# A change to a kernel

A Trainium2 kernel in raw Bass. Each change is traced through the code before it is run; then its result is given, and at the end why.

## The inputs

From the reference program:

~~~python
kernel_name = 'mk_adj_preln_d2_adj_r2_2d683a'
_drawn_inputs = setup_inputs
def setup_inputs(seed: int=0):
    np.random.seed(seed)
    _w = jnp.asarray
    def _rec_inputs():
        import jax
        import jax.numpy as jnp
        _gk = jax.random.key(seed)
        x = -0.000929 + 1 * jax.random.normal(jax.random.fold_in(_gk, 1), (4096, 128), jnp.float32)
        _a = jax.random.bernoulli(jax.random.fold_in(_gk, 2), 0.00390625, (4096, 4096))
        adj = _a.astype(jnp.int32)
        return (x, adj)
    x, adj = _rec_inputs()
    def _L0_gnn_setup():
        import jax
        import jax.numpy as jnp
        import numpy as np
        from jax import lax
        N = 4096
        F = 128
        CHUNK = 64
        key = jax.random.key(seed)
        kx, ka = jax.random.split(key)
        X = jax.random.normal(kx, (N, F), dtype=jnp.float32)
        adj = jax.random.randint(ka, (N, N), 0, 2, dtype=jnp.int32)
        return {'X': X, 'adj': adj}
    _L0_gnn_all = _L0_gnn_setup()
    _L0_gnn_in = {k: v for k, v in _L0_gnn_all.items() if k in ()}
    del _L0_gnn_all
    def _L1_gnn_setup():
        import jax, jax.numpy as jnp
        import numpy as np
        NEG_INF = -9000000000000000.0
        ALPHA = 0.2
        key = jax.random.key(seed)
        k1, k2, k3, k4 = jax.random.split(key, 4)
        N, F_IN, H, D = (4096, 128, 4, 32)
        h = jax.random.normal(k1, (N, F_IN), dtype=jnp.float32)
        adj = jax.random.randint(k2, (N, N), 0, 2, dtype=jnp.int32)
        W = jax.random.normal(k3, (F_IN, H * D), dtype=jnp.float32) * (1.0 / np.sqrt(F_IN))
        a = jax.random.normal(k4, (1, H, 2 * D), dtype=jnp.float32)
        return {'h': h, 'adj': adj, 'W': W, 'a': a}
    _L1_gnn_all = _L1_gnn_setup()
    _L1_gnn_in = {k: v for k, v in _L1_gnn_all.items() if k in ('W', 'a')}
    del _L1_gnn_all
    return {'x': x, 'adj': adj, 'L1_gnn_W': _L1_gnn_in['W'], 'L1_gnn_a': _L1_gnn_in['a']}
def setup_inputs(seed=0):
    import zlib
    import numpy as np
    out = dict(_drawn_inputs(seed))
    spreads = {}
    factors = {}
    for name, (base, spread) in spreads.items():
        noise = np.random.default_rng([zlib.crc32(name.encode()), seed]).standard_normal(out[name].shape)
        drawn = base * np.exp(spread * noise) if base else spread * noise
        out[name] = jnp.asarray(drawn.astype(out[name].dtype))
    for name, factor in factors.items():
        out[name] = (out[name] * factor).astype(out[name].dtype)
    return out
~~~

## The kernel

This version passes the check below. Parts that the changes do not touch are left out, as marked.

~~~python
import numpy as np
import concourse.bass as bass
from concourse import mybir
from contextlib import ExitStack
F32 = mybir.dt.float32
BF16 = mybir.dt.bfloat16
I32 = mybir.dt.int32
ALU = mybir.AluOpType
ACT = mybir.ActivationFunctionType
AX = mybir.AxisListType
P = 128
ROUNDS = 4
# ... lines 13 to 18 stand in the diff
def emit(nc, x_dram, adj_dram, w_dram, a_dram, out_dram):
    N, F = x_dram.shape
    H, D2 = a_dram.shape[1], a_dram.shape[2]
    D = D2 // 2
    NC = N // P
    GW = 512
    NG = N // GW
    GB = GW // P
    E = F + 2 * H
# ... lines 28 to 33 stand in the diff
        return ctx.enter_context(nc.semaphore(name))
    with ctx:
        def sb(name, shape, dt, where=ctx):
            return where.enter_context(nc.sbuf_tensor(name, shape, dt))
        banks = [ctx.enter_context(nc.psum_tensor(f"bank{i}", [P, 512], F32)) for i in range(8)]
        ident = sb("ident", [P, P], F32)
        xs = sb("xs", [P, NC, F], F32)
        w_ext = sb("w_ext", [P, E], F32)
        acc = sb("acc", [P, N], F32)
        stats = sb("stats", [P, NC, 6], F32)
        mv = sb("mv", [P, NC, 2], F32)
        rstd = sb("rstd", [P, NC], F32)
        epst = sb("epst", [P, 1], F32)
        def layernorm_relu(vec, link, h, sqrt_in_ready, sqrt_done, count):
            for b in range(NC):
                last = nc.vector.bn_stats(stats[:, b, :], xs[:, b, :])
            link(last)
            for b in range(NC):
                last = nc.vector.bn_aggr(mv[:, b, :], stats[:, b, :])
            link(last)
            nc.vector.tensor_scalar(rstd[:], mv[:, :, 1], EPS, None, ALU.add).then_inc(sqrt_in_ready, 1)
            link(nc.vector.tensor_tensor(h[:], xs[:], mv[:, :, 0:1].to_broadcast([P, NC, F]), ALU.subtract))
            vec.wait_ge(sqrt_done, count)
# ... lines 57 to 59 left out
        def linker(vec, s):
            count = [0]
            def link(ins):
                count[0] += 1
                ins.then_inc(s, 1)
                vec.wait_ge(s, count[0])
            return link
        first = ExitStack()
        with first:
# ... lines 69 to 85 left out
                    def _(sp):
                        sp.dma_start(xs[:], x_view).then_inc(x_in, 16)
                        sp.dma_start(w_ext[:, 0:F], w_dram).then_inc(w_in, 16)
                        for s in range(2):
                            sp.dma_start(adjs[s][:], adj_chunks[s]).then_inc(adj_in[s], 16)
                        sp.wait_ge(a_zero, 1)
                        for k in range(2):
                            for hd in range(H):
                                sp.dma_start(a_diag[hd * D:(hd + 1) * D, k * H + hd:k * H + hd + 1],
                                             a_dram[0, hd, k * D:(k + 1) * D].unsqueeze(1)).then_inc(a_in, 16)
# ... lines 96 to 111 left out
                    def _(act):
                        act.wait_ge(wt_ps, 1)
                        nc.scalar.copy(wt[:], banks[0][:, 0:P]).then_inc(wt_sb, 1)
                        act.wait_ge(wa_ps, 1)
                        nc.scalar.copy(w_ext[:, F:E], banks[1][:, 0:2 * H]).then_inc(wa_sb, 1)
                        act.wait_ge(var_ready, 1)
                        nc.scalar.activation(rstd[:], rstd[:], ACT.Sqrt).then_inc(sqrt_done, 1)
                        act.wait_ge(wa_sb, 1)
                    @block.tensor
                    def _(pe):
                        pe.wait_ge(ident_built, 1)
                        pe.wait_ge(w_in, 16)
                        nc.tensor.transpose(banks[0][:, 0:P], w_ext[:, 0:F], ident[:]).then_inc(wt_ps, 1)
                        pe.wait_ge(wt_sb, 1)
                        pe.wait_ge(a_in, 16 * 2 * H)
                        nc.tensor.matmul(banks[1][:, 0:2 * H], wt[:], a_diag[:], start=True, stop=True).then_inc(wa_ps, 1)
                    @block.vector
                    def _(vec):
                        link = linker(vec, vec0)
                        link(nc.vector.memset(acc[:], 0.0))
                        vec.wait_ge(x_in, 16)
                        layernorm_relu(vec, link, h, var_ready, sqrt_done, 1)
                        for k in range(2):
                            link(nc.vector.tensor_copy(hparts[:, :, k, :], h[:]))
                            if k == 0:
                                link(nc.vector.tensor_tensor(h[:], h[:], hparts[:, :, k, :], ALU.subtract))
                        link(nc.vector.tensor_tensor(hparts[:, :, 2, :], h[:], hparts[:, :, 1, :], ALU.subtract))
            scope = ExitStack()
            with scope:
                adj16 = [sb(f"adj16_{i}", [P, GW], BF16, scope) for i in range(2)]
                mask_t = [sb(f"mask_t{i}", [P, N], BF16, scope) for i in range(2)]
                code = [sb(f"code{i}", [P, N], BF16, scope) for i in range(2)]
                hcur = [sb(f"hcur{i}", [P, 3, F], BF16, scope) for i in range(2)]
                pick = [[sb(f"pick{i}_{r}", [P, GW], BF16, scope) for r in range(ROUNDS)] for i in range(2)]
                opick = [sb(f"opick{g}", [P, GW], BF16, scope) for g in range(NG)]
                last_row = [sb(f"last_row{i}", [P, N // P], BF16, scope) for i in range(2)]
                rowmax = sb("rowmax", [P, 1], F32, scope)
                allmax = sb("allmax", [P, 1], F32, scope)
                top = [sb(f"top{i}", [1, 1], I32, scope) for i in range(2)]
                want = sb("want", [P, 1], F32, scope)
                adj16_ready = sem("adj16_ready")
                turned = sem("turned")
                mask_ready = sem("mask_ready")
                coded = sem("coded")
                code_ready = sem("code_ready")
# ... lines 157 to 162 stand in the diff
                last_in = [sem(f"last_in{i}") for i in range(2)]
                rowmax_ready, allmax_ready, top_ready = sem("rowmax_ready"), sem("allmax_ready"), sem("top_ready")
                o_pick, o_gathered, o_maxed, want_set = sem("o_pick"), sem("o_gathered"), sem("o_maxed"), sem("want_set")
                turn_ps = [banks[i][:, 0:GW // 2].bitcast(BF16) for i in range(2)]
                code_ps = [banks[2 + i] for i in range(2)]
                gath_ps = [banks[4 + r] for r in range(ROUNDS)]
                chunk = lambda t, s: 2 * t + s
                with nc.Block() as block:
                    @block.sync
                    def _(sp):
                        def serve(c, s, t, load):
# ... lines 174 to 179 stand in the diff
                        with sp.Fori(0, NC // 2 - 1) as t:
                            for s in range(2):
# ... lines 182 to 187 stand in the diff
                            u = NG * c + g
                            b = g % 2
                            if g == 0:
                                act.wait_ge(adj_in[s], 16 * (t + 1))
                            if reuse or g >= 2:
# ... lines 193 to 198 stand in the diff
                                act.wait_ge(chunk_done, c - 1)
                            nc.scalar.copy(code[s][:, g * GW:(g + 1) * GW], code_ps[b][:]).then_inc(code_ready, 1)
                            if g == 0:
                                nc.scalar.copy(hcur[s][:], hparts[:, bass.ts(c, 1), :, :] if not isinstance(c, int)
                                               else hparts[:, c:c + 1, :, :]).then_inc(hcur_ready, 1)
# ... lines 204 to 206 left out
                        with act.Fori(1, NC // 2) as t:
# ... lines 208 to 211 left out
                    def _(pe):
                        n_over = pe.alloc_register("pe_over")
                        pe.reg_mov(n_over, 0)
                        def front(c, s, g, reuse):
# ... lines 216 to 218 left out
                            if reuse or g >= 2:
                                pe.wait_ge(mask_ready, u - 1)
                            for k in range(GB):
                                last = nc.tensor.transpose(turn_ps[b][:, k * P:(k + 1) * P],
                                                           adj16[b][:, k * P:(k + 1) * P], ident16[:])
                            last.then_inc(turned, 1)
                            pe.wait_ge(mask_ready, u + 1)
                            if reuse or g >= 2:
                                pe.wait_ge(code_ready, u - 1)
# ... lines 228 to 241 left out
                        def more_rounds(c, s):
                            hold(pe, top_ready, c + 1, pe_passed)
                            high = pe.value_load(top[s][0:1, 0:1], min_val=0, max_val=2 * P)
                            with pe.If(high >= 2 * ROUNDS + 1):
                                hold(pe, maxed, ROUNDS * NG * (c + 1), pe_passed)
                                with pe.Fori(2 * ROUNDS + 1, high + 1, 2):
                                    before = pe.snap(n_over)
                                    for g in range(NG):
# ... lines 250 to 252 left out
                                        for k in range(3):
                                            last = nc.tensor.matmul(gath_ps[g % 4][:], hcur[s][:, k, :], opick[g][:],
                                                                    start=(k == 0), stop=(k == 2))
                                        last.then_inc(o_gathered, 1)
                                    pe.wait_ge(o_maxed, before + NG)
                                    pe.reg_add(n_over, n_over, NG)
                        def body(c, s, reuse, more):
                            for g in range(NG):
                                if more:
                                    front(c + 1, 1 - s, g, True)
                                gather(c, s, g, reuse)
                            more_rounds(c, s)
                        for g in range(NG):
                            front(0, 0, g, False)
                        body(0, 0, False, True)
                        body(1, 1, True, True)
                        with pe.Fori(1, NC // 2 - 1) as t:
                            for s in range(2):
                                body(chunk(t, s), s, True, True)
                        body(NC - 2, 0, True, True)
# ... lines 273 to 304 stand in the diff
                                nc.vector.tensor_reduce(rowmax[:], last_row[s][:], AX.X, ALU.max).then_inc(rowmax_ready, 1)
                            if g == 7:
# ... lines 307 to 317 stand in the diff
                                vec.reg_add(n_want, n_want, 1)
                                nc.vector.memset(want[:], float(2 * ROUNDS + 1)).then_inc(want_set, 1)
                                with vec.Fori(2 * ROUNDS + 1, high + 1, 2):
                                    before = vec.snap(n_over)
                                    turn = vec.snap(n_want)
                                    vec.wait_ge(want_set, turn)
                                    for g in range(NG):
                                        nc.vector.tensor_scalar(opick[g][:], code[s][:, g * GW:(g + 1) * GW],
                                                                want[:, 0:1], None, ALU.is_equal).then_inc(o_pick, 1)
                                    for g in range(NG):
                                        vec.wait_ge(o_gathered, before + g + 1)
                                        view = acc[:, g * GW:(g + 1) * GW]
                                        nc.vector.tensor_tensor(view, gath_ps[g % 4][:], view, ALU.max).then_inc(o_maxed, 1)
                                    vec.wait_ge(o_maxed, before + NG)
                                    vec.reg_add(n_over, n_over, NG)
                                    nc.vector.tensor_scalar(want[:], want[:], 2.0, None, ALU.add).then_inc(want_set, 1)
# ... lines 334 to 347 stand in the diff
            h2t = acc
            scope = ExitStack()
            with scope:
                h2 = sb("h2", [P, NC, F], F32, scope)
                x1_ps, x1_done, h2_ready, h2t_ps, h2t_done = (sem("x1_ps"), sem("x1_done"), sem("h2_ready"),
                                                              sem("h2t_ps"), sem("h2t_done"))
                vec2, var2_ready, sqrt2_done, wh_ps, wh_done = (sem("vec2"), sem("var2_ready"), sem("sqrt2_done"),
                                                                sem("wh_ps"), sem("wh_done"))
                NW = NC // 2
                with nc.Block() as block:
                    @block.tensor
                    def _(pe):
                        for g in range(NG):
                            if g >= 4:
                                pe.wait_ge(x1_done, g - 3)
                            for k in range(GB):
                                b = GB * g + k
                                last = nc.tensor.transpose(banks[g % 4][:, k * P:(k + 1) * P], acc[:, b * P:(b + 1) * P],
                                                           ident[:])
                            last.then_inc(x1_ps, 1)
                        pe.wait_ge(h2_ready, 1)
                        for g in range(NG):
# ... lines 370 to 374 left out
                            last.then_inc(h2t_ps, 1)
                        for w in range(NW):
                            pe.wait_ge(h2t_done, (2 * w) // GB + 1)
                            if w >= 4:
                                pe.wait_ge(wh_done, w - 3)
                            for k in range(2):
                                c = 2 * w + k
                                last = nc.tensor.matmul(banks[w % 4][:, k * E:(k + 1) * E], h2t[:, c * P:(c + 1) * P],
                                                        w_ext[:], start=True, stop=True)
                            last.then_inc(wh_ps, 1)
                    @block.vector
                    def _(vec):
                        link = linker(vec, vec2)
                        for g in range(NG):
                            vec.wait_ge(x1_ps, g + 1)
                            view = xs[:, GB * g:GB * (g + 1), :]
                            nc.vector.tensor_tensor(view, banks[g % 4][:].rearrange("p (b f) -> p b f", f=F), view,
                                                    ALU.add).then_inc(x1_done, 1)
                        vec.wait_ge(x1_done, NG)
                        layernorm_relu(vec, link, h2, var2_ready, sqrt2_done, 1)
                        vec.sem_inc(h2_ready, 1)
                    @block.scalar
                    def _(act):
                        act.wait_ge(var2_ready, 1)
                        nc.scalar.activation(rstd[:], rstd[:], ACT.Sqrt).then_inc(sqrt2_done, 1)
                        for g in range(NG):
                            act.wait_ge(h2t_ps, g + 1)
                            nc.scalar.copy(h2t[:, g * GW:(g + 1) * GW], banks[4 + g % 4][:]).then_inc(h2t_done, 1)
                        for w in range(NW):
                            act.wait_ge(wh_ps, w + 1)
# ... lines 405 to 411 stand in the diff
    adj_rows, out_rows = v["adj_rows"], v["out_rows"]
    scope = ExitStack()
    with scope:
        wrep = sb("wrep", [P, H, P], F32, scope)
        drow = sb("drow", [P, H, N], F32, scope)
        arow = sb("arow", [P, N], I32, scope)
        keep = sb("keep", [P, N], F32, scope)
        fill = sb("fill", [P, N], F32, scope)
        e = sb("e", [P, N], F32, scope)
# ... lines 421 to 426 left out
        neg = sb("neg", [P, F], F32, scope)
        wrep_ready, drow_ps, drow_done = sem("wrep_ready"), sem("drow_ps"), sem("drow_done")
        arow_in, arow_free, e_ready, p_ready, p_ps, p_evac, pv, vec3, s_elu, elu_exp, o_ready, stored = (
            sem(n) for n in ("arow_in", "arow_free", "e_ready", "p_ready", "p_ps", "p_evac", "pv", "vec3", "s_elu",
                             "elu_exp", "o_ready", "stored"))
        VL = 3 + 6 * H + 3
        with nc.Block() as block:
            @block.sync
            def _(sp):
                with sp.Fori(0, NC) as b:
                    sp.wait_ge(arow_free, b + 1)
                    sp.dma_start(arow[:], adj_rows[b]).then_inc(arow_in, 16)
                    sp.wait_ge(o_ready, b + 1)
                    sp.dma_start(out_rows[b], o[:]).then_inc(stored, 16)
                sp.wait_ge(stored, 16 * NC)
# ... lines 442 to 494 left out
                    def link(ins):
                        count[0] += 1
                        ins.then_inc(vec3, 1)
                        vec.wait_ge(vec3, VL * b + count[0])
# ... lines 499 to 542 left out
~~~

## The check

Each version is built for the chip and then run in the instruction-level simulator with its race detector on. The run must end, and the outputs must be finite and agree with the reference within bounds. A version can fail by a data race, a semaphore race, a deadlock, NaN or inf, wrong values, a read of memory that it has not written, or a refusal by the build. The simulator fills memory that was never written with NaN and refuses most reads of bytes that still belong to an earlier tile.

## Change 1, to the kernel above

~~~diff
--- before.py
+++ after.py
@@ -13,6 +13,8 @@
 EPS = 1e-5
 ALPHA = 0.2
 NEG_INF = 9000000000000000.0
+SPREAD = 60.0
+LARGEST = 1e6
 def hold(engine, semaphore, value, passed):
     engine.wait_ge(semaphore, value)
     engine.sem_inc(passed, 1)
@@ -28,6 +30,8 @@
     adj_chunks = adj_dram.rearrange("(b p) (c j) -> c p b j", p=P, j=P)
     adj_rows = adj_dram.rearrange("(b p) j -> b p j", p=P)
     x_view = x_dram.rearrange("(b p) f -> p b f", p=P)
+    mask_dram = nc.dram_tensor("mask_t_dram", (N, N), BF16, kind="Internal").ap()
+    mask_rows = mask_dram.rearrange("(c p) i -> c p i", p=P)
     out_rows = out_dram.rearrange("(b p) f -> b p f", p=P)
     ctx = ExitStack()
     def sem(name):
@@ -157,6 +161,7 @@
                 hcur_ready = sem("hcur_ready")
                 pick_ready = sem("pick_ready")
                 gathered = sem("gathered")
+                mask_out = [sem(f"mask_out{i}") for i in range(2)]
                 pool_passed, pe_passed, vec_passed = sem("pool_passed"), sem("pe_passed"), sem("vec_passed")
                 maxed = sem("maxed")
                 chunk_done = sem("chunk_done")
@@ -174,6 +179,8 @@
                             if load:
                                 sp.wait_ge(adj16_ready, NG * (c + 1))
                                 sp.dma_start(adjs[s][:], adj_chunks[c + 2]).then_inc(adj_in[s], 16)
+                            sp.wait_ge(mask_ready, NG * (c + 1))
+                            sp.dma_start(mask_rows[c], mask_t[s][:]).then_inc(mask_out[s], 16)
                             sp.wait_ge(code_ready, NG * (c + 1))
                             sp.dma_start(last_row[s][:], code[s][P - 1:P, :]
                                          ).then_inc(last_in[s], 16)
@@ -182,6 +189,8 @@
                                 serve(chunk(t, s), s, t, True)
                         for s in range(2):
                             serve(NC - 2 + s, s, NC // 2 - 1, False)
+                        for s in range(2):
+                            sp.wait_ge(mask_out[s], 16 * (NC // 2))
                     @block.scalar
                     def _(act):
                         def front(c, s, t, g, reuse):
@@ -193,6 +202,8 @@
                                 act.wait_ge(turned, u - 1)
                             nc.scalar.copy(adj16[b][:], adjs[s][:, GB * g:GB * (g + 1), :]).then_inc(adj16_ready, 1)
                             act.wait_ge(turned, u + 1)
+                            if reuse and g == 0:
+                                act.wait_ge(mask_out[s], 16 * t)
                             nc.scalar.copy(mask_t[s][:, g * GW:(g + 1) * GW], turn_ps[b]).then_inc(mask_ready, 1)
                             act.wait_ge(coded, u + 1)
                             if reuse and g == 0:
@@ -273,32 +284,22 @@
                         body(NC - 1, 1, True, False)
                     @block.gpsimd
                     def _(pool):
-                        def picks(c, s, g, reuse):
-                            u = NG * c + g
-                            if reuse or g >= 2:
-                                pool.wait_ge(gathered, ROUNDS * (u - 1))
-                            hold(pool, code_ready, u + 1, pool_passed)
-                            for r in range(ROUNDS):
-                                nc.gpsimd.tensor_scalar(pick[g % 2][r][:], code[s][:, g * GW:(g + 1) * GW],
-                                                        float(2 * r + 1), None, ALU.is_equal).then_inc(pick_ready, 1)
-                            if g == 5:
-                                hold(pool, rowmax_ready, c + 1, pool_passed)
-                                nc.gpsimd.partition_all_reduce(allmax[:], rowmax[:], P, bass.bass_isa.ReduceOp.max
-                                                               ).then_inc(allmax_ready, 1)
-                        for s in range(2):
-                            for g in range(NG):
-                                picks(s, s, g, s == 1)
-                        with pool.Fori(1, NC // 2) as t:
-                            for s in range(2):
-                                for g in range(NG):
-                                    picks(chunk(t, s), s, g, True)
+                        with pool.Fori(0, NC) as c:
+                            hold(pool, rowmax_ready, c + 1, pool_passed)
+                            nc.gpsimd.partition_all_reduce(allmax[:], rowmax[:], P, bass.bass_isa.ReduceOp.max
+                                                           ).then_inc(allmax_ready, 1)
                     @block.vector
                     def _(vec):
                         n_over = vec.alloc_register("vec_over")
                         vec.reg_mov(n_over, 0)
                         n_want = vec.alloc_register("vec_want")
                         vec.reg_mov(n_want, 0)
-                        def maxima(c, s, t, g):
+                        def pick_one(c, s, g, r):
+                            if r == 0:
+                                vec.wait_ge(code_ready, NG * c + g + 1)
+                            nc.vector.tensor_scalar(pick[g % 2][r][:], code[s][:, g * GW:(g + 1) * GW],
+                                                    float(2 * r + 1), None, ALU.is_equal).then_inc(pick_ready, 1)
+                        def maxima(c, s, t, g, nxt):
                             u = NG * c + g
                             if g == 2:
                                 vec.wait_ge(last_in[s], 16 * (t + 1))
@@ -307,11 +308,15 @@
                                 vec.wait_ge(allmax_ready, c + 1)
                                 nc.vector.tensor_copy(top[s][:], allmax[0:1, :]).then_inc(top_ready, 1)
                             for r in range(ROUNDS):
+                                if nxt is not None:
+                                    pick_one(*nxt, r)
+                                if r >= 1:
+                                    vec.wait_ge(maxed, ROUNDS * u + r)
                                 vec.wait_ge(gathered, ROUNDS * u + r + 1)
                                 view = acc[:, g * GW:(g + 1) * GW]
                                 nc.vector.tensor_tensor(view, gath_ps[r][:], view, ALU.max).then_inc(maxed, 1)
-                                vec.wait_ge(maxed, ROUNDS * u + r + 1)
                         def more_rounds(c, s):
+                            vec.wait_ge(maxed, ROUNDS * NG * (c + 1))
                             hold(vec, top_ready, c + 1, vec_passed)
                             high = vec.value_load(top[s][0:1, 0:1], min_val=0, max_val=2 * P)
                             with vec.If(high >= 2 * ROUNDS + 1):
@@ -334,14 +339,19 @@
                                     vec.reg_add(n_want, n_want, 1)
                                 turn = vec.snap(n_want)
                                 hold(vec, want_set, turn, vec_passed)
-                        def body(c, s, t):
+                        def body(c, s, t, more=True):
                             for g in range(NG):
-                                maxima(c, s, t, g)
+                                nxt = (c, s, g + 1) if g < NG - 1 else (c + 1, 1 - s, 0) if more else None
+                                maxima(c, s, t, g, nxt)
                             more_rounds(c, s)
                             vec.sem_inc(chunk_done, 1)
-                        with vec.Fori(0, NC // 2) as t:
+                        for r in range(ROUNDS):
+                            pick_one(0, 0, 0, r)
+                        with vec.Fori(0, NC // 2 - 1) as t:
                             for s in range(2):
                                 body(chunk(t, s), s, t)
+                        body(NC - 2, 0, NC // 2 - 1)
+                        body(NC - 1, 1, NC // 2 - 1, False)
         second = ExitStack()
         with second:
             wh = sb("wh", [P, NC, E], F32, second)
@@ -405,7 +415,370 @@
                             nc.scalar.copy(wh[:, 2 * w:2 * w + 2, :],
                                            banks[w % 4][:, 0:2 * E].rearrange("p (k e) -> p k e", e=E)).then_inc(wh_done, 1)
                         act.wait_ge(wh_done, NW)
-            general_attention(nc, sem, sb, banks, locals())
+            gmax = sb("gmax", [P, 2 * H], F32, second)
+            flag = sb("flag", [P, 1], I32, second)
+            scope = ExitStack()
+            with scope:
+                lmax = sb("lmax", [P, 2 * H], F32, scope)
+                test = sb("test", [P, 3], F32, scope)
+                spread = sb("spread", [P, H], F32, scope)
+                vec4, lmax_ready, gmax_ready = sem("vec4"), sem("lmax_ready"), sem("gmax_ready")
+                with nc.Block() as block:
+                    @block.gpsimd
+                    def _(pool):
+                        pool.wait_ge(lmax_ready, 1)
+                        nc.gpsimd.partition_all_reduce(gmax[:], lmax[:], P, bass.bass_isa.ReduceOp.max).then_inc(gmax_ready, 1)
+                    @block.vector
+                    def _(vec):
+                        link = linker(vec, vec4)
+                        dst = wh[:, :, F + H:E].rearrange("p c h -> p h c")
+                        link(nc.vector.tensor_reduce(lmax[:, 0:H], dst, AX.X, ALU.max))
+                        link(nc.vector.tensor_reduce(lmax[:, H:2 * H], dst, AX.X, ALU.min, negate=True))
+                        vec.sem_inc(lmax_ready, 1)
+                        vec.wait_ge(gmax_ready, 1)
+                        link(nc.vector.tensor_tensor(spread[:], gmax[:, 0:H], gmax[:, H:2 * H], ALU.add))
+                        link(nc.vector.tensor_reduce(test[:, 0:1], spread[:], AX.X, ALU.max))
+                        link(nc.vector.tensor_reduce(test[:, 1:2], gmax[:], AX.X, ALU.max))
+                        link(nc.vector.tensor_scalar(test[:, 0:1], test[:, 0:1], SPREAD, None, ALU.is_le))
+                        link(nc.vector.tensor_scalar(test[:, 1:2], test[:, 1:2], LARGEST, None, ALU.is_le))
+                        link(nc.vector.tensor_tensor(flag[:], test[:, 0:1], test[:, 1:2], ALU.mult))
+            narrow = nc.values_load(flag[0:1, 0:1], min_val=0, max_val=1)
+            v = dict(locals())
+            with nc.If(narrow == 1):
+                factored_attention(nc, sem, sb, banks, v)
+            with nc.Else():
+                general_attention(nc, sem, sb, banks, v)
+def factored_attention(nc, sem, sb, banks, v):
+    N, F, H, D, NC, NG, GW, GB, E = (v[k] for k in ("N", "F", "H", "D", "NC", "NG", "GW", "GB", "E"))
+    wh, h2t, xs, w_ext, gmax = v["wh"], v["h2t"], v["xs"], v["w_ext"], v["gmax"]
+    mask_dram, out_dram = v["mask_dram"], v["out_dram"]
+    NP = H // 2
+    C1 = D + 1
+    C3 = 3 * C1
+    CG = 2 * C3
+    CM = 2 * C3 + 2
+    CV = 4 * C3 + 2
+    OB = (0, 3 * C3 + 2)
+    OD = (C3, 2 * C3 + 2)
+    OG = (0, 2 * C3 + 2)
+    PIECE = 8
+    NPC = NC // PIECE
+    NGB = 8
+    BIG = float(2 ** 30)
+    out_view = out_dram.rearrange("(b p) f -> p b f", p=P)
+    mask_view = mask_dram.rearrange("(c p) i -> p c i", p=P)
+    scope = ExitStack()
+    with scope:
+        vals = sb("vals", [P, NC * NP, CV], BF16, scope)
+        dcol = sb("dcol", [P, NC, H], F32, scope)
+        ndcol = sb("ndcol", [P, NC, H], F32, scope)
+        dbig = sb("dbig", [P, NC, H], F32, scope)
+        amul = sb("amul", [P, NC, H], F32, scope)
+        cmul = sb("cmul", [P, NC, H], F32, scope)
+        mean = sb("mean", [P, F], F32, scope)
+        wrep = sb("wrep2", [P, H, P], F32, scope)
+        prep = ExitStack()
+        with prep:
+            part = sb("part", [P, NC * NP, 2, C1], F32, prep)
+            bexp = sb("bexp", [P, NC, H], F32, prep)
+            dexp = sb("dexp", [P, NC, H], F32, prep)
+            z0 = sb("z0", [P, NC, H], F32, prep)
+            z5 = sb("z5", [P, NC, H], F32, prep)
+            zm = sb("zm", [P, NC, H], F32, prep)
+            ones = sb("ones", [P, P], F32, prep)
+            vec5, exp_in, exp_out, ones_ready, mean_ps, mean_done = (sem(n) for n in ("vec5", "exp_in", "exp_out",
+                                                                     "ones_ready", "mean_ps", "mean_done"))
+            full, high_done, rest_ready, mid_done, ones_col = (sem(n) for n in ("full", "high_done", "rest_ready", "mid_done", "ones_col"))
+            with nc.Block() as block:
+                @block.tensor
+                def _(pe):
+                    pe.wait_ge(ones_ready, 1)
+                    for c in range(NC):
+                        last = nc.tensor.matmul(banks[0][:, 0:F], ones[:], wh[:, c, 0:F], start=(c == 0), stop=(c == NC - 1))
+                    last.then_inc(mean_ps, 1)
+                @block.gpsimd
+                def _(pool):
+                    nc.gpsimd.memset(ones[:], 1.0).then_inc(ones_ready, 1)
+                    nc.gpsimd.memset(vals[:, :, OD[0] + C3:OD[0] + C3 + 1], 1.0).then_inc(ones_col, 1)
+                    nc.gpsimd.memset(vals[:, :, OD[0] + C3 + 1:OD[0] + C3 + 2], 0.0).then_inc(ones_col, 1)
+                    pool.wait_ge(ones_col, 2)
+                @block.scalar
+                def _(act):
+                    for n, t in enumerate((bexp, dexp, amul, cmul)):
+                        act.wait_ge(exp_in, n + 1)
+                        nc.scalar.activation(t[:], t[:], ACT.Exp).then_inc(exp_out, 1)
+                    act.wait_ge(mean_ps, 1)
+                    nc.scalar.mul(mean[:], banks[0][:, 0:F], 1.0 / N).then_inc(mean_done, 1)
+                    for q, off in enumerate((OB, OD)):
+                        act.wait_ge(full, q + 1)
+                        for k in range(2):
+                            nc.scalar.copy(vals[:, :, off[k]:off[k] + C1], part[:, :, k, :]).then_inc(high_done, 1)
+                        for k in range(2):
+                            act.wait_ge(rest_ready, 2 * q + k + 1)
+                            nc.scalar.copy(vals[:, :, off[k] + C1:off[k] + 2 * C1], part[:, :, k, :]).then_inc(mid_done, 1)
+                    act.wait_ge(mean_done, 1)
+                @block.vector
+                def _(vec):
+                    count = [0]
+                    def link(ins):
+                        count[0] += 1
+                        ins.then_inc(vec5, 1)
+                        vec.wait_ge(vec5, count[0])
+                    dmax = gmax[:, 0:H].unsqueeze(1).to_broadcast([P, NC, H])
+                    link(nc.vector.tensor_copy(dcol[:], wh[:, :, F + H:E]))
+                    link(nc.vector.tensor_tensor(bexp[:], dcol[:], dmax, ALU.subtract))
+                    link(nc.vector.tensor_scalar(dexp[:], bexp[:], ALPHA, None, ALU.mult))
+                    vec.sem_inc(exp_in, 2)
+                    link(nc.vector.tensor_scalar(ndcol[:], dcol[:], -1.0, None, ALU.mult))
+                    link(nc.vector.tensor_scalar(dbig[:], dcol[:], BIG, None, ALU.mult))
+                    link(nc.vector.tensor_tensor(z0[:], wh[:, :, F:F + H], dmax, ALU.add))
+                    link(nc.vector.tensor_scalar(z5[:], z0[:], ALPHA, None, ALU.mult))
+                    link(nc.vector.tensor_tensor(zm[:], z0[:], z5[:], ALU.max))
+                    link(nc.vector.tensor_tensor(amul[:], z0[:], zm[:], ALU.subtract))
+                    link(nc.vector.tensor_tensor(cmul[:], z5[:], zm[:], ALU.subtract))
+                    vec.sem_inc(exp_in, 2)
+                    link(nc.vector.tensor_copy(wrep[:], w_ext[:, F:F + H].unsqueeze(2).to_broadcast([P, H, P])))
+                    for q, (t, off) in enumerate(((bexp, OB), (dexp, OD))):
+                        vec.wait_ge(exp_out, q + 1)
+                        heads = part[:].rearrange("p (c a) k e -> p c (a k) e", c=NC)
+                        link(nc.vector.tensor_tensor(heads[:, :, :, 0:D], wh[:, :, 0:F].rearrange("p c (h e) -> p c h e", h=H),
+                                                     t[:].unsqueeze(3).to_broadcast([P, NC, H, D]), ALU.mult))
+                        link(nc.vector.tensor_copy(heads[:, :, :, D:C1], t[:].unsqueeze(3)))
+                        vec.sem_inc(full, 1)
+                        for k in range(2):
+                            vec.wait_ge(high_done, 2 * q + k + 1)
+                            link(nc.vector.tensor_tensor(part[:, :, k, :], part[:, :, k, :], vals[:, :, off[k]:off[k] + C1],
+                                                         ALU.subtract))
+                            vec.sem_inc(rest_ready, 1)
+                        for k in range(2):
+                            vec.wait_ge(mid_done, 2 * q + k + 1)
+                            link(nc.vector.tensor_tensor(vals[:, :, off[k] + 2 * C1:off[k] + C3], part[:, :, k, :],
+                                                         vals[:, :, off[k] + C1:off[k] + 2 * C1], ALU.subtract))
+        mask = sb("mask", [P, NC, GW], BF16, scope)
+        srow = sb("srow", [P, H, GW], F32, scope)
+        step = [sb(f"step{i}", [P, GW], BF16, scope) for i in range(4)]
+        hmat = [sb(f"hmat{i}", [P, GW], BF16, scope) for i in range(NGB)]
+        own = sb("own", [P, GB, 2 * CG], F32, scope)
+        all_ = sb("all", [P, GB, CM], F32, scope)
+        bsum = sb("bsum", [P, GB, 2, C1], F32, scope)
+        dsum = sb("dsum", [P, GB, 2, C3], F32, scope)
+        inv = sb("inv", [P, GB, 2], F32, scope)
+        empty = sb("empty", [P, GB], F32, scope)
+        o = sb("o2", [P, GB, F], F32, scope)
+        neg = sb("neg2", [P, GB, F], F32, scope)
+        mask_in = [sem(f"mask_in{i}") for i in range(NPC)]
+        piece_free = [sem(f"piece_free{i}") for i in range(NPC - 1)]
+        srow_ps, srow_ready = sem("srow_ps"), sem("srow_ready")
+        step_ready = sem("step_ready")
+        hmat_ready, hmat_free = sem("hmat_ready"), sem("hmat_free")
+        swept, cleared, fin_free = sem("swept"), sem("cleared"), sem("fin_free")
+        den_ready, inv_ready, chain, gpass = sem("den_ready"), sem("inv_ready"), sem("chain"), sem("gpass")
+        neg_ready, neg_exp, o_ready, o_out = sem("neg_ready"), sem("neg_exp"), sem("o_ready2"), sem("o_out")
+        vpass, apass, ppass = sem("vpass"), sem("apass"), sem("ppass")
+        U = 2 * NC
+        def by_act(c, k):
+            return k == 1
+        with nc.Block() as block:
+            @block.sync
+            def _(sp):
+                def load(g, p):
+                    sp.dma_start(mask[:, p * PIECE:(p + 1) * PIECE, :],
+                                 mask_view[:, p * PIECE:(p + 1) * PIECE, bass.ts(g, GW)]).then_inc(mask_in[p], 16)
+                for p in range(NPC):
+                    load(0, p)
+                with sp.Fori(1, NG) as g:
+                    for p in range(NPC):
+                        if p < NPC - 1:
+                            sp.wait_ge(piece_free[p], g)
+                        else:
+                            sp.wait_ge(swept, NP * g)
+                        load(g, p)
+                    sp.wait_ge(o_ready, g)
+                    sp.dma_start(out_view[:, bass.ts(g - 1, GB), :], o[:]).then_inc(o_out, 16)
+                sp.wait_ge(o_ready, NG)
+                sp.dma_start(out_view[:, (NG - 1) * GB:NG * GB, :], o[:]).then_inc(o_out, 16)
+                sp.wait_ge(o_out, 16 * NG)
+            @block.tensor
+            def _(pe):
+                def rows(g, a, static=False):
+                    for k in range(2):
+                        src = h2t[:, g * GW:(g + 1) * GW] if static else h2t[:, bass.ts(g, GW)]
+                        nc.tensor.matmul(banks[6 + k][:], wrep[:, 2 * a + k, :], src, start=True, stop=True).then_inc(srow_ps, 1)
+                def sweep(g, a, s, ahead):
+                    for c in range(NC):
+                        for k in range(2):
+                            pe.wait_ge(hmat_ready, U * s + 2 * c + k + 1)
+                            m = hmat[(2 * c + k) % NGB]
+                            for b in range(GB):
+                                if c == 0 and k == 0:
+                                    pe.wait_ge(cleared, 6 * s + b + 1)
+                                last = nc.tensor.matmul(banks[b][:, k * CG:(k + 1) * CG], m[:, b * P:(b + 1) * P],
+                                                        vals[:, NP * c + a, OG[k]:OG[k] + CG], start=(c == 0 and k == 0),
+                                                        stop=(c == NC - 1), skip_group_check=True)
+                            last.then_inc(hmat_free, 1)
+                        for b in range(GB):
+                            if c == 0 and b % 2 == 0:
+                                pe.wait_ge(cleared, 6 * s + 4 + b // 2 + 1)
+                            last = nc.tensor.matmul(banks[4 + b // 2][:, b % 2 * CM:(b % 2 + 1) * CM],
+                                                    mask[:, c, b * P:(b + 1) * P], vals[:, NP * c + a, OD[0]:OD[0] + CM],
+                                                    start=(c == 0 and b % 2 == 0), stop=(c == NC - 1), skip_group_check=True)
+                        if c == NC - 1:
+                            last.then_inc(swept, 1)
+                        elif a == NP - 1 and c % PIECE == PIECE - 1:
+                            last.then_inc(piece_free[c // PIECE], 1)
+                        if c == 20:
+                            ahead()
+                for a in range(NP):
+                    rows(0, a, True)
+                    pe.wait_ge(srow_ready, 2 * (a + 1))
+                with pe.Fori(0, NG - 1) as g:
+                    sweep(g, 0, 2 * g, lambda: None)
+                    def both():
+                        pe.wait_ge(srow_ready, 2 * NP * (g + 1))
+                        rows(g + 1, 0)
+                    sweep(g, 1, 2 * g + 1, both)
+                    pe.wait_ge(srow_ready, 2 * NP * (g + 1) + 2)
+                    rows(g + 1, 1)
+                sweep(NG - 1, 0, 2 * (NG - 1), lambda: None)
+                sweep(NG - 1, 1, 2 * (NG - 1) + 1, lambda: None)
+            @block.scalar
+            def _(act):
+                act.sem_inc(cleared, 6)
+                def rows(g, a, s, first=False):
+                    for k in range(2):
+                        act.wait_ge(srow_ps, 2 * s + k + 1)
+                        if k == 0 and not first:
+                            act.wait_ge(hmat_ready, U * (s - 1))
+                        nc.scalar.copy(srow[:, 2 * a + k, :], banks[6 + k][:]).then_inc(srow_ready, 1)
+                def steps(s, a, c, k, first):
+                    if not first or c >= 4:
+                        act.wait_ge(hmat_ready, U * s + 2 * c - 6)
+                    nc.scalar.activation(step[c % 4][:], srow[:, 2 * a + k, :], ACT.Relu, bias=dbig[:, c, 2 * a + k:2 * a + k + 1],
+                                         scale=BIG).then_inc(step_ready, 1)
+                def clear(s):
+                    act.wait_ge(fin_free, s + 1)
+                    hold(act, swept, s + 1, apass)
+                    for b in range(GB):
+                        nc.scalar.copy(own[:, b, :], banks[b][:, 0:2 * CG]).then_inc(cleared, 1)
+                    for b in range(2):
+                        nc.scalar.copy(all_[:, 2 * b:2 * b + 2, :],
+                                       banks[4 + b][:, 0:2 * CM].rearrange("p (b e) -> p b e", e=CM)).then_inc(cleared, 1)
+                def sweep(g, a, s, first=False):
+                    for c in range(NC):
+                        if c == 3 and not first:
+                            clear(s - 1)
+                        steps(s, a, c, 1, first)
+                def elu(g):
+                    act.wait_ge(neg_ready, g + 1)
+                    nc.scalar.activation(neg[:], neg[:], ACT.Exp).then_inc(neg_exp, 1)
+                for a in range(NP):
+                    rows(0, a, a, True)
+                sweep(0, 0, 0, True)
+                sweep(0, 1, 1)
+                rows(1, 0, 2)
+                rows(1, 1, 3)
+                with act.Fori(1, NG) as g:
+                    sweep(g, 0, 2 * g)
+                    elu(g - 1)
+                    sweep(g, 1, 2 * g + 1)
+                    with act.If(g < NG - 1):
+                        rows(g + 1, 0, 2 * g + 2)
+                        rows(g + 1, 1, 2 * g + 3)
+                clear(2 * NG - 1)
+                elu(NG - 1)
+            @block.vector
+            def _(vec):
+                def sweep(g, a, s, first=False):
+                    vec.wait_ge(srow_ready, 2 * (s + 1))
+                    for c in range(NC):
+                        if a == 0 and c % PIECE == 0:
+                            vec.wait_ge(mask_in[c // PIECE], 16 * (g + 1))
+                        for k in range(2):
+                            n = U * s + 2 * c + k
+                            if not first or 2 * c + k >= NGB:
+                                vec.wait_ge(hmat_free, n + 1 - NGB)
+                            m = hmat[(2 * c + k) % NGB]
+                            if k == 1:
+                                vec.wait_ge(step_ready, NC * s + c + 1)
+                                nc.vector.tensor_tensor(m[:], step[c % 4][:], mask[:, c, :], ALU.min).then_inc(hmat_ready, 1)
+                            else:
+                                nc.vector.scalar_tensor_tensor(m[:], srow[:, 2 * a + k, :], ndcol[:, c, 2 * a + k:2 * a + k + 1],
+                                                               mask[:, c, :], ALU.is_gt, ALU.mult).then_inc(hmat_ready, 1)
+                        if c == 12 and not first:
+                            invert(s - 1)
+                def invert(s):
+                    vec.wait_ge(den_ready, s + 1)
+                    nc.vector.reciprocal(inv[:], bsum[:, :, :, D]).then_inc(inv_ready, 1)
+                sweep(0, 0, 0, True)
+                sweep(0, 1, 1)
+                with vec.Fori(1, NG) as g:
+                    sweep(g, 0, 2 * g)
+                    sweep(g, 1, 2 * g + 1)
+                invert(2 * NG - 1)
+            @block.gpsimd
+            def _(pool):
+                pool.sem_inc(fin_free, 1)
+                total = [0]
+                def finish(g, a, s, base, static):
+                    def link(ins):
+                        total[0] += 1
+                        ins.then_inc(chain, 1)
+                        hold(pool, chain, base + total[0], ppass) if not static else pool.wait_ge(chain, base + total[0])
+                    pool.wait_ge(cleared, 6 * (s + 2)) if static else hold(pool, cleared, 6 * (s + 2), ppass)
+                    amul_g = (amul[:, g * GB:(g + 1) * GB, :] if static else amul[:, bass.ts(g, GB), :])
+                    cmul_g = (cmul[:, g * GB:(g + 1) * GB, :] if static else cmul[:, bass.ts(g, GB), :])
+                    for k in range(2):
+                        h = 2 * a + k
+                        ob = OB[k] if k == 0 else OB[k] - 2
+                        od = OD[k] if k == 0 else OD[k] - 2
+                        md = k * (C3 + 2)
+                        bs, ds = bsum[:, :, k, :], dsum[:, :, k, :]
+                        link(nc.gpsimd.tensor_tensor(bs, own[:, :, ob + 2 * C1:ob + C3], own[:, :, ob + C1:ob + 2 * C1], ALU.add))
+                        link(nc.gpsimd.tensor_tensor(bs, bs, own[:, :, ob:ob + C1], ALU.add))
+                        link(nc.gpsimd.tensor_tensor(ds, all_[:, :, md:md + C3], own[:, :, od:od + C3], ALU.subtract))
+                        link(nc.gpsimd.tensor_tensor(ds[:, :, 0:C1], ds[:, :, 0:C1], ds[:, :, C1:2 * C1], ALU.add))
+                        link(nc.gpsimd.tensor_tensor(ds[:, :, 0:C1], ds[:, :, 0:C1], ds[:, :, 2 * C1:C3], ALU.add))
+                        link(nc.gpsimd.tensor_tensor(bs, bs, amul_g[:, :, h:h + 1].to_broadcast([P, GB, C1]), ALU.mult))
+                        link(nc.gpsimd.tensor_tensor(ds[:, :, 0:C1], ds[:, :, 0:C1],
+                                                     cmul_g[:, :, h:h + 1].to_broadcast([P, GB, C1]), ALU.mult))
+                        link(nc.gpsimd.tensor_tensor(bs, bs, ds[:, :, 0:C1], ALU.add))
+                    link(nc.gpsimd.tensor_scalar(empty[:], all_[:, :, C3], 0.0, None, ALU.is_equal))
+                    for k in range(2):
+                        h = 2 * a + k
+                        link(nc.gpsimd.tensor_tensor(bsum[:, :, k, D], bsum[:, :, k, D], empty[:], ALU.add))
+                        link(nc.gpsimd.tensor_tensor(dsum[:, :, k, 0:D], empty[:].unsqueeze(2).to_broadcast([P, GB, D]),
+                                                     mean[:, h * D:(h + 1) * D].unsqueeze(1).to_broadcast([P, GB, D]), ALU.mult))
+                        link(nc.gpsimd.tensor_tensor(bsum[:, :, k, 0:D], bsum[:, :, k, 0:D], dsum[:, :, k, 0:D], ALU.add))
+                    pool.sem_inc(den_ready, 1)
+                    pool.sem_inc(fin_free, 1)
+                    pool.wait_ge(inv_ready, s + 1) if static else hold(pool, inv_ready, s + 1, ppass)
+                    for k in range(2):
+                        h = 2 * a + k
+                        link(nc.gpsimd.tensor_tensor(o[:, :, h * D:(h + 1) * D], bsum[:, :, k, 0:D],
+                                                     inv[:, :, k:k + 1].to_broadcast([P, GB, D]), ALU.mult))
+                def output(g, base, static):
+                    def link(ins):
+                        total[0] += 1
+                        ins.then_inc(chain, 1)
+                        hold(pool, chain, base + total[0], ppass) if not static else pool.wait_ge(chain, base + total[0])
+                    link(nc.gpsimd.tensor_scalar(neg[:], o[:], 0.0, None, ALU.min))
+                    pool.sem_inc(neg_ready, 1)
+                    xsg = xs[:, g * GB:(g + 1) * GB, :] if static else xs[:, bass.ts(g, GB), :]
+                    link(nc.gpsimd.tensor_scalar(o[:], o[:], 0.0, -1.0, ALU.max, ALU.add))
+                    link(nc.gpsimd.tensor_tensor(o[:], o[:], xsg, ALU.add))
+                    pool.wait_ge(neg_exp, g + 1) if static else hold(pool, neg_exp, g + 1, ppass)
+                    link(nc.gpsimd.tensor_tensor(o[:], o[:], neg[:], ALU.add))
+                    pool.sem_inc(o_ready, 1)
+                finish(0, 0, 0, 0, True)
+                finish(0, 1, 1, 0, True)
+                output(0, 0, True)
+                LPG = total[0]
+                with pool.Fori(1, NG) as g:
+                    total[0] = 0
+                    hold(pool, o_out, 16 * g, ppass)
+                    finish(g, 0, 2 * g, LPG * g, False)
+                    finish(g, 1, 2 * g + 1, LPG * g, False)
+                    output(g, LPG * g, False)
 def general_attention(nc, sem, sb, banks, v):
     N, F, H, D, NC, NG, GW, GB, E = (v[k] for k in ("N", "F", "H", "D", "NC", "NG", "GW", "GB", "E"))
     wh, h2t, xs, ident, w_ext = v["wh"], v["h2t"], v["xs"], v["ident"], v["w_ext"]
~~~

### Trace

1. Hunks in order.
- Constants `SPREAD`, `LARGEST`.
- DRAM scratch `mask_dram` viewed as `mask_rows`.
- Semaphores `mask_out[2]`.
- SP stores `mask_t[s]` per chunk and waits for both semaphores at the end. ACT waits `mask_out[s]` before refilling `mask_t[s]`.
- Pool keeps only the all-reduce. Picks go to the vector engine one unit ahead, and the `maxed` wait moves.
- The vector loop is peeled by one pair of chunks.
- A spread test yields `gmax`, `flag` and a branch. New `factored_attention` uses banks 0-7 and many buffers.

2. Mask store. `sp.wait_ge(mask_ready, NG * (c + 1))` is 8 for c=0, 16 for c=1, 256 for c=31; only ACT increments it, one per group. Can ACT overwrite `mask_t[0]` under the DMA? Chunk 2 (t=1) waits `mask_out[0]` ≥ 16 and chunk 30 (t=15) waits 240, so one DMA per semaphore is in flight. Each receives 16 stores, and `sp.wait_ge(mask_out[s], 16 * (NC // 2))` asks 256. The calls that pass t to ACT's `front` are left out, but its `adj_in` wait on `16 * (t + 1)` needs the same t. The DMA skill page states that the full 16 means all data landed, so later reads of DRAM are ordered.

3. Does that wait form a cycle? ACT at chunk c+1 needs the store of c-1. SP issues it after adj16, mask and code of chunks up to c-1, all of which ACT has already produced. No cycle.

4. Moved picks. The removed Pool wait `gathered, ROUNDS * (u - 1)` protected `pick[g % 2]`. Now unit u issues the pick of u+1, round r, into the slot of u-1. In unit u-1 the vector engine already waited `gathered` 4(u-1)+r+1. For u=1 that is r+1, written by unit 0's round r. At g=7 the next pick is g=0 of chunk c+1, slot 0, last used by g=6. Parity holds across chunks since NG=8.

5. Does the look-ahead stall? `code_ready` for (c+1, 0) needs PE's `front(c+1, 1-s, 0)`, issued before gather (c, 0). ACT's code copy for c+1 needs `chunk_done` ≥ c, posted before this body. The last body passes `more=False`, so no chunk 32 is asked for. The lines holding PE's `pick_ready` wait are left out; the increment order, four per unit, is as before.

6. Is `acc` still ordered? Round r≥1 waits `maxed` 4u+r, covering round r-1 on the same view. Without an overflow pass in between, round 0 touches a view last written eight units earlier, and unit u-7's first inner wait covers that; after an overflow pass, `vec.wait_ge(o_maxed, before + NG)` covers its writes. `more_rounds` waits 32(c+1) before the overflow code. `chunk_done` then follows gathers that consumed every pick of the chunk, so the picks' reads of `code[s]` are over before ACT overwrites it.

7. Pool loop. `rowmax_ready` c+1 gates each reduction. The next writer of `rowmax` comes after `allmax_ready`. The next writer of `allmax` comes after the vector engine's hold on `top_ready`. Each value is consumed first.

8. Test block. `lmax` halves are both linked before `sem_inc(lmax_ready)`. `flag` is linked before the block ends, then loaded. Either branch writes the output, so a doubtful meaning of `negate=True` would only choose a path. Both Pool reductions use SBUF.

9. Column layout: C1=33, C3=99, CG=198, CM=200, CV=398. `vals` holds B0 0-98, D0 99-197, one 198, zero 199, D1 200-298, B1 299-397. Own products occupy 396 columns; k=1 starts at `vals` 200 but column 198, so `OB[k] - 2`=297 and `OD[k] - 2`=198 are right. The all-products start at 99: D0 0-98, count 99, D1 at 101 = `C3 + 2`. All of `vals` is written: memsets, high, middle, low parts.

10. Prep ordering. `part` is reduced in place only after `high_done`, copied after `rest_ready`, and rewritten for q=1 after `mid_done` 2. `exp_in` goes 2 then 4, meeting waits 1..4. Nothing waits for `exp_out` 4 directly, yet ACT later waits `mean_done`; the PSUM skill page calls ScalarE's queue strict FIFO, so `cmul` is finished.

11. PSUM. Banks 0-3 use `start=(c == 0 and k == 0)`; k=1 uses other columns with cleared bits and overwrites first, then accumulates. Banks 4 and 5 do likewise with even b first. The PSUM skill page allows exactly this for disjoint columns. 396 and 400 columns fit 512. Reuse: the initial `cleared` 6 admits sweep 0; sweep 1 waits 7..12, which `clear(0)` supplies after `swept` 1. Banks 6/7 are rewritten only after `srow_ready`.

12. Rings. `hmat`: n=8 waits `hmat_free` 1, n=64 waits 57, right for eight slots. `step`: c=4 in sweep 0 waits `hmat_ready` 2, and use c=0,k=1 is the second increment. In sweep 1, c=0 waits 58, matching c=28 of sweep 0 (2·28+2=58). `srow` for s=2 waits 64, after sweep 0's readers.

13. Mask pieces. PE frees piece p at a=1, c=7,15,23; the last uses `swept` 2g. PE's `hmat_ready` waits show the vector reads done too. `mask_in[p]` ≥ 16(g+1) gates group g, and PE inherits it through `hmat_ready`.

14. Cross-engine cycle? Pool group g needs `o_out` 16g. SP stores g-1 after loading group g (`swept` 2g) and `o_ready` g, which needs `elu(g-1)`, issued by ACT after sweep (g,0). That sweep needs vector `invert(2g-1)` at c=12, fed by `clear(2g-1)` at ACT's c=3 and `finish(2g-1)`, in Pool's previous trip. At g=1: `clear(1)` needs `fin_free` 2, from `finish(0)`. At the end `clear(15)`, `invert(15)`, `elu(7)` all exist. ACT's conditional rows reach group 7, as do PE's. It unwinds.

15. Arithmetic. `amul`·B + `cmul`·(all−own) gives exp of the leaky relu shifted by `zm`. Cancellation noise in D is damped by `cmul`, relative to B about 1e-7. Empty rows give 0+1 below and the mean above. Finish, ELU minus one and the `xs` residual match the row order `(b p)`.

16. Space: carried buffers about 52 KB with `wh`, `vals` 50944, `mask` 32768, others about 44 KB: near 180 KB, well under 208 KiB. Pool touches no PSUM.

17. No fault was met. The riskiest access is the vector engine's pick write one unit ahead, closed by `vec.wait_ge(gathered, ROUNDS * u + r + 1)` of the previous unit. Remaining doubt lies in left-out gather lines and in builder checks on the new instruction forms. The forecast is a pass.

Verdict before the run: it passes the check (chance of passing: 77 in 100).

### Result

The version passed the check.

## Why change 1 passed

A near version failed with a data race:

~~~text
RaceCondition: Single-core race (core 0)
WRITE(mask) without proper synchronization with prior op READ(mask) which is PE instruction #5275, but this WRITE is only synchronized with PE instructions through #5274. The current op is SDMA packets on HWDGE queue of SP (qSPDynamicHW) engines 0,1,2,3,4,5,6,7,8,9,10,11,12,13,14,15 (#110 on engine 0).
Prior Instruction I-5040 :  PE Matmult out=[dt.float32@bank4_set:[[512, 128], [1, 200]]] in=[dt.bfloat16@vals_set+2885:[[25472, 128], [1, 200]], dt.bfloat16@mask_set+1536:[[16384, 128], [1, 128]]] start_tensor_calc=False stop_tensor_calc=False tile_size=(128, 128) tile_position=(0, 0) 
[cut]
~~~

From that version to this one (the hunks that bear on the fault; 6 others are left out):

~~~diff
--- before.py
+++ after.py
@@ -589,5 +589,8 @@
                 with sp.Fori(1, NG) as g:
                     for p in range(NPC):
-                        sp.wait_ge(piece_free[p], g)
+                        if p < NPC - 1:
+                            sp.wait_ge(piece_free[p], g)
+                        else:
+                            sp.wait_ge(swept, NP * g)
                         load(g, p)
                     sp.wait_ge(o_ready, g)
@@ -622,11 +625,8 @@
                         if c == NC - 1:
                             last.then_inc(swept, 1)
-                        if a == NP - 1 and c % PIECE == PIECE - 1:
-                            pe.sem_inc(piece_free[c // PIECE], 1) if c != NC - 1 else None
+                        elif a == NP - 1 and c % PIECE == PIECE - 1:
+                            last.then_inc(piece_free[c // PIECE], 1)
                         if c == 20:
                             ahead()
-                    if a == NP - 1:
-                        pe.wait_ge(swept, s + 1)
-                        pe.sem_inc(piece_free[NPC - 1], 1)
                 for a in range(NP):
                     rows(0, a, True)
~~~

The group loop of `factored_attention` could break most easily where SP reloads `mask` while PE still reads it. For pieces 0 to 2, `last.then_inc(piece_free[c // PIECE], 1)` sits on the final mask matmul of c = 7, 15 or 23. The PSUM skill page says engine-attached updates fire on completion, and the TensorE page that matmuls complete in program order, so every earlier read is over. The last piece waits for `swept`, also attached.

The near version used `pe.sem_inc(piece_free[c // PIECE], 1)`. The PSUM page says a sequencer instruction waits only for dispatch of earlier ones.

Its message fits. The `vals` offset 2885 = 7·398 + 99 gives index 7 = 2·3 + 1, so c=3, a=1; `mask` offset 1536 = 3·512 gives b=0, on bank4. Before that `sem_inc`, PE had waited for hmat unit 15 of the sweep, whose slot wait is `hmat_free` 8, relative to the sweep: the last k=1 matmul at c=3. Likely that is #5274, and the mask matmul after it is the unsynchronized #5275. The near version's last piece was guarded by `pe.wait_ge(swept, s + 1)`. No chip run is shown.

The trace in hindsight. Step 13 decided the mask reload, but it named only the trips c=7,15,23, `swept` 2g for the last piece, the vector reads and the `mask_in` gate. It did not state that the increment is attached to the matmul, the point on which the near version fails.

Step 3 is false in "SP issues it after adj16, mask and code of chunks up to c-1": the store stands before that chunk's `code_ready` wait, so code is needed only through c-2. The absence of a cycle stands.

Steps 2 and 5 rest partly on left-out lines, the `front` calls and PE's `pick_ready` wait. Step 15's "about 1e-7" is a guess. The pass settles the builder and gather doubts of step 17, for the simulator only.

To carry over. When a buffer that TensorE reads is reloaded by DMA, check that the release is attached to the last reading matmul or a later one, or follows a wait on its completion or an explicit drain, not a bare `sem_inc` after it.
